# A change to a kernel

A Trainium2 kernel in raw Bass. Each change is traced through the code before it is run; then its result is given, and at the end why.

## The inputs

From the reference program:

~~~python
kernel_name = 'mk_sandwich_d1_jaxref_r2_826f98'
_drawn_inputs = setup_inputs
def setup_inputs(seed: int=0):
    np.random.seed(seed)
    _w = jnp.asarray
    def _L0_attn_setup():
        import math
        import jax, jax.numpy as jnp
        import numpy as np
        N_HEAD = 16
        STEP_DIM = 4
        def _make_mask(T):
            m = jnp.tril(jnp.ones((T, T), dtype=jnp.float32))
            cols = jnp.arange(T)
            keep_col = cols % STEP_DIM != STEP_DIM - 1
            return m * keep_col[None, :].astype(jnp.float32)
        key = jax.random.key(seed)
        ks = jax.random.split(key, 9)
        B, T, C = (2, 1024, 512)
        s = 1.0 / math.sqrt(C)
        return {'x': jax.random.normal(ks[0], (B, T, C), dtype=jnp.float32), 'Wq': jax.random.normal(ks[1], (C, C), dtype=jnp.float32) * s, 'bq': jnp.zeros((C,), dtype=jnp.float32), 'Wk': jax.random.normal(ks[2], (C, C), dtype=jnp.float32) * s, 'bk': jnp.zeros((C,), dtype=jnp.float32), 'Wv': jax.random.normal(ks[3], (C, C), dtype=jnp.float32) * s, 'bv': jnp.zeros((C,), dtype=jnp.float32), 'Wp': jax.random.normal(ks[4], (C, C), dtype=jnp.float32) * s, 'bp': jnp.zeros((C,), dtype=jnp.float32)}
    _L0_attn_in = _L0_attn_setup()
    def _L0_ffn_setup():
        import jax, jax.numpy as jnp
        import numpy as np
        NUM_OPS, B, T, D = (8, 8, 256, 512)
        key = jax.random.key(seed)
        k1, k2, k3, k4 = jax.random.split(key, 4)
        x = jax.random.normal(k1, (B, T, D), dtype=jnp.float32)
        W = jax.random.normal(k2, (NUM_OPS, D, D), dtype=jnp.float32) * 0.02
        b = jnp.zeros((NUM_OPS, D), dtype=jnp.float32)
        logits = 0.001 * jax.random.normal(k3, (NUM_OPS,), dtype=jnp.float32)
        u = jax.random.uniform(k4, (NUM_OPS,), dtype=jnp.float32, minval=1e-06, maxval=1.0 - 1e-06)
        return {'x': x, 'W': W, 'b': b, 'logits': logits, 'u': u}
    _L0_ffn_in = _L0_ffn_setup()
    _d = {'L0_attn_x': _L0_attn_in['x'], 'L0_attn_Wq': _L0_attn_in['Wq'], 'L0_attn_bq': _L0_attn_in['bq'], 'L0_attn_Wk': _L0_attn_in['Wk'], 'L0_attn_bk': _L0_attn_in['bk'], 'L0_attn_Wv': _L0_attn_in['Wv'], 'L0_attn_bv': _L0_attn_in['bv'], 'L0_attn_Wp': _L0_attn_in['Wp'], 'L0_attn_bp': _L0_attn_in['bp'], 'L0_ffn_W': _L0_ffn_in['W'], 'L0_ffn_b': _L0_ffn_in['b'], 'L0_ffn_logits': _L0_ffn_in['logits'], 'L0_ffn_u': _L0_ffn_in['u']}
    _x0 = _d['L0_attn_x']
    _d['L0_attn_x'] = jax.random.normal(jax.random.fold_in(jax.random.key(seed), 1), (4, 2048, 512), dtype=_x0.dtype)
    del _x0
    return _d
def setup_inputs(seed=0):
    import zlib
    import numpy as np
    out = dict(_drawn_inputs(seed))
    spreads = {'L0_attn_bq': (0.0, 0.1),
     'L0_attn_bk': (0.0, 0.1),
     'L0_attn_bv': (0.0, 0.1),
     'L0_attn_bp': (0.0, 0.1),
     'L0_ffn_b': (0.0, 0.1)}
    factors = {}
    for name, (base, spread) in spreads.items():
        noise = np.random.default_rng([zlib.crc32(name.encode()), seed]).standard_normal(out[name].shape)
        drawn = base * np.exp(spread * noise) if base else spread * noise
        out[name] = jnp.asarray(drawn.astype(out[name].dtype))
    for name, factor in factors.items():
        out[name] = (out[name] * factor).astype(out[name].dtype)
    return out
~~~

## The kernel

This version passes the check below. Parts that the changes do not touch are left out, as marked.

~~~python
import concourse.bass as bass
from concourse import mybir
from contextlib import ExitStack
def chunks(w):
    out, at = [], 0
    while w - at > 512:
        n = min(512, w - at - 96)
        out.append((at, n))
        at += n
    out.append((at, w - at))
    return out
def most_chunks(j):
    return max(len(chunks(384 * j + 96 * (r + 1))) for r in range(4))
def width(j, sb):
    return (512, 512, 344, 176)[max(sb - 3 * j + 1, 0)]
def p_blocks(NB, NJ):
    buf, first, before, held = {}, {}, {}, {}
# ... lines 18 to 31 left out
class Order:
    LONG = ((15, 20, 26, 27), (40, 40, 31, 35), (51, 51, 41, 42), (63, 57, 46, 58))
    AHEAD, QK, ROW, V, FINISH, EACH = 45, 25, 30, 25, 12, 6
    SWITCH = 100
    LAG = {"pe": 150, "act": 250, "dve": 220, "gp": 200, "sp": 2600, "hbm": 0}
    ENGINES = "pe", "act", "dve", "gp", "sp", "hbm"
# ... lines 38 to 54 stand in the diff
        return whole + [3 * j + 1, 3 * j + 2] * self.narrow_added(u, g)
    def sum_blocks(self, u, g):
        j = u % self.NJ
# ... lines 58 to 79 stand in the diff
        if not self.BATCH or k or u == 0:
            return [(r, r + 1) for r in range(4)]
        return [(0, 4)]
# ... lines 83 to 85 left out
        self.NJ, self.NU = NJ, NB * NJ
# ... lines 87 to 111 left out
        _, lists, self.bank, self.emptier, self.times = min(plans, key=lambda plan: plan[0])
        self.pe, self.act, self.dve, self.gp, self.sp, self.hbm = (lists[e] for e in self.ENGINES)
    def add(self, engine, rank, ns, name, needs=(), takes=()):
        self.steps[engine, *name] = (rank, ns, needs, takes)
# ... lines 116 to 124 left out
    def startup(self):
        add = self.add
# ... lines 127 to 140 left out
        for n, at in enumerate((-89, -100, -1.9, -1.85, 0.1)):
# ... lines 142 to 147 left out
        for n, at in enumerate((-87, -1.8, 0.2)):
# ... lines 149 to 153 left out
        for n, at in ((1, -60), (0, -59.5)):
# ... lines 155 to 157 left out
        for n, at in ((2, -1.5), (3, 0.3), (4, 0.4)):
            add("act", at, 2000, ("whigh", n), [("dve", "scales", 2 if n == 4 else 1)])
            add("dve", at, 2400, ("wlow", n), [("act", "whigh", n)])
        add("dve", 0.3, 500, ("fold", 0), [("hbm", "land", "b"), ("dve", "wlow", 1, 0)])
        add("pe", 0.3, 3500, ("fold",), [("dve", "fold", 0), ("act", "centre", 3), ("dve", "wlow", 0, 3)], [("psW", ("dve", "fold", 1))])
        add("dve", 0.3, 600, ("fold", 1), [("pe", "fold"), ("hbm", "land", "b")])
# ... lines 164 to 171 stand in the diff
        r0, r1 = self.batch(k, u, r)
        if r == r1 - 1:
            self.add("gp", rank, 600, ("rstd", k, u, r0), [("dve", "stats", k, u, i) for i in range(r0, r1)] + [("dve", "consts")])
        done = ("gp", "rstd", k, u, r0)
# ... lines 176 to 186 left out
    def turn(self, k, u, r, rank, after, before=()):
        add = self.add
# ... lines 189 to 193 left out
    def emptying(self, job):
        return ("dve", "join", 1 if job[0] == "p" else 3, *job[1:]) if job[0] in "pf" else ("act", "evac", job)
    def project(self, job, rank, n, ns, needs):
# ... lines 197 to 203 stand in the diff
            return
        self.add("act", rank, ns, ("evac", job), [("pe", "proj", job, 3)],
                 [("SC2", ("gp", "rest", job))] if job[0] in "qk" else [])
    def front(self, u):
        add, NJ, j = self.add, self.NJ, u % self.NJ
# ... lines 209 to 216 left out
        for mt in range(4):
            for which in "kq":
                job = (which, u, mt)
# ... lines 220 to 236 left out
    def attend(self, u):
        add, j = self.add, u % self.NJ
        last = 3 * j + 2
        for g in range(4):
# ... lines 241 to 253 left out
            add("sp", s - 0.2, 1300, ("shift", u, g), [("sp", "turn_m", u, g)]
                + [("pe", "score", u - 1, g, 3 * ((u - 1) % self.NJ) + 2, a) for a in range(4) if u])
            blocks = self.sum_blocks(u, g)
            for sb in range(last + 1):
# ... lines 258 to 276 stand in the diff
                if sb in self.added(u, g):
# ... lines 278 to 289 stand in the diff
                w = 512 if sb == "acc" else width(j, sb)
                if sb == "acc":
                    was = self.added(u, g)[-1]
# ... lines 293 to 299 stand in the diff
                before = [("pe", "sum", u, g, sb)]
            add("dve", s + 0.95, 1600, ("invert", u, g), before
# ... lines 302 to 308 left out
        if sb in self.sum_blocks(u, g):
            return "pe", "sum", u, g, sb
        return ("pe", "sum", u, g, "acc") if sb == 0 else (self.adder_on(u, g, sb, a), *self.adder(u, g, sb, a))
    def finish(self, u):
        add, s = self.add, 4 * u + 4
        for r in range(4):
            at = self.place(s, self.FINISH + self.EACH * r)
            n = 4 * u + r
# ... lines 317 to 329 stand in the diff
        left = {key: len(set(step[2])) for key, step in self.steps.items()}
        lists = {e: [] for e in self.ENGINES}
# ... lines 332 to 338 left out
        bank, emptier, held = {}, {}, [(None, None)] * self.BANKS
# ... lines 340 to 401 left out
        for key, step in self.steps.items():
# ... lines 403 to 462 left out
    def wait_ge(self, sem, value):
        if self.seen.get(sem.name, 0) < value:
            self.e.wait_ge(sem, value)
            self.seen[sem.name] = value
def sandwich_block(nc, x, Wq, Wk, Wv, bias, Wp, bp, Wf, bf, logits, uni, cf, cb, out):
    F32 = mybir.dt.float32
    F16 = mybir.dt.float16
# ... lines 470 to 474 left out
    AX = mybir.AxisListType
    RMAX = bass.bass_isa.ReduceOp.max
    NB, T, C = x.shape
    H, D = 16, 32
    NJ = T // 512
    NU = NB * NJ
    MW = 176
    T0 = (0, 168, 336)
# ... lines 483 to 486 left out
    with ctx:
        def sb(name, shape, dt):
            return ctx.enter_context(nc.sbuf_tensor(name, shape, dt))
# ... lines 490 to 493 left out
        V = sb("V", [128, 3 * NJ, 512], F32)
# ... lines 495 to 499 left out
        QKH = sb("QKH", [128, 2, 512], F16)
# ... lines 501 to 503 left out
        P = sb("P", [128, 4, 4, 512], F32)
        OTH = sb("OTH", [128, 4, 512], F16)
# ... lines 506 to 526 stand in the diff
        NHALF = sb("NHALF", [128, 4], F32)
        NM = sb("NM", [128, 2, 2, 4], F32)
        BIA = sb("BIA", [128, 3, 4], F32)
# ... lines 530 to 544 stand in the diff
        IDB = CB[:, 0:128]
        MASKM = CB[:, 128:640]
# ... lines 547 to 554 stand in the diff
            return ctx.enter_context(nc.semaphore(name))
# ... lines 556 to 563 stand in the diff
        d_w = [sem(f"d_w{n}") for n in range(5)]
        d_x = [sem(f"d_x{r}") for r in range(4)]
        d_r = [sem(f"d_r{i}") for i in range(3)]
        d_o = [sem(f"d_o{i}") for i in range(4)]
        d_qk = {w: [sem(f"d_{w}{m}") for m in range(4)] for w in "qk"}
        d_m = [sem(f"d_m{g}") for g in range(4)]
        d_h = sem("d_h")
        d_t = [sem(f"d_t{r}") for r in range(4)]
        d_f = [sem(f"d_f{i}") for i in range(2)]
        PARTS = (((0, 126, 0), (126, 2, 126)), ((0, 1, 128), (1, 126, 129), (127, 1, 255)),
# ... lines 574 to 580 stand in the diff
            for s in steps:
                name, n = signals(s)
# ... lines 583 to 586 left out
        PE = counted(order.pe, lambda s: {
            "proj": ("w", int(s[0] == "proj" and s[2] == 3)), "fold": ("w", 1), "allmax": ("x", 1), "allspread": ("x", 1), "peak": ("m", 1),
            "score": ("qk", 1), "pv": ("pv", 1), "sum": ("u", 1)}[s[0]])
        AC = counted(order.act, lambda s: ({"q": ("q", 2), "k": ("q", 1), "v": ("v", 1)}[s[1][0]] if s[0] == "evac" else
# ... lines 591 to 599 stand in the diff
            "olow": ("o", 1)}[s[0]])
        staged = max(DV[s] for s in (("wlow", 0, 3), ("wlow", 1, 3), ("wlow", 2)))
        q_job = [s[1] for s in order.act if s[0] == "high"]
        q_slot = {s: n for n, s in enumerate(q_job)}
        t_was, held = {}, {}
# ... lines 605 to 611 left out
        p_buf, p_acc, p_prev = p_blocks(NB, NJ)
        def bank(*step):
            return acc[:, order.bank[step], :]
        def emptied(engine, *step):
# ... lines 616 to 619 left out
            if step[0] == "evac":
                return {"q": a_q, "k": a_q, "v": a_v}[step[1][0]], AC[step]
# ... lines 622 to 628 stand in the diff
            return XP[:, n, :, :] if n < 2 else XF[:, n - 2, :, :].rearrange("p (l k) n -> p l (k n)", l=2)
        def yx(u, r):
            n = 4 * u + r
            return YX[:, n % 3, :] if n < 4 * NU - 1 else XR[:, 0, :]
        def resid(u, r):
            return XR[:, (4 * u + r) % 3, :] if u < NU - 1 else XB[:, r, :]
        def resid_in(u, r):
            n = 4 * u + r
            return (d_r[n % 3], 16 * (n // 3 + 1)) if u < NU - 1 else (d_x[r], 16 * (len(PARTS[r]) * NU + 1))
        def summed(u, g, sb_, a):
# ... lines 639 to 646 stand in the diff
        def turned_m(u, g):
            return d_h, 16 * (m_slot[u, g] + 1)
        def normed(k, u, r):
            step = ("norm", k, u, r)
# ... lines 651 to 667 left out
        def _(e):
# ... lines 669 to 672 left out
            for s in order.sp:
# ... lines 674 to 736 left out
                elif kind == "shift":
# ... lines 738 to 742 left out
                    for l in range(2):
                        e.dma_start(QST[96 + l:97 + l, 4 * g:4 * g + 4, :], MROW[16 * l:16 * l + 16, :]).then_inc(d_m[g], 16)
                elif kind == "turn_m":
                    u, g = s[1:]
                    n = 4 * u + g
# ... lines 748 to 754 stand in the diff
                    if u == NU - 1:
                        sp.wait_ge(g_p, GP["low", 1, u, r])
                    else:
                        sp.wait_ge(d_o[n % 3], 16 * (n // 3))
                    e.dma_start(resid(u, r), rows(x, u, r)).then_inc(resid_in(u, r)[0], 16)
# ... lines 760 to 769 left out
        def _(e):
            gp = Lean(e)
            for s in order.gp:
# ... lines 773 to 782 left out
                elif kind == "low":
# ... lines 784 to 788 left out
                    e.tensor_tensor(half[:, 1, :], src, half[:, 0, :], ALU.subtract).then_inc(g_p, 1)
                elif kind == "rest":
                    job = s[1]
                    i, n = q_slot[job] % 2, 384 if job[0] == "k" else 512
                    gp.wait_ge(a_h, AC["high", job])
# ... lines 794 to 808 stand in the diff
                    e.tensor_tensor(OTL[:, g, :], SC[:, 1, :], OTH[:, g, :], ALU.subtract).then_inc(g_o, 1)
        @block.scalar
        def _(e):
            ac = Lean(e)
            factor = None
            for s in order.act:
# ... lines 815 to 863 left out
                elif kind == "evac":
# ... lines 865 to 868 left out
                    if name in "qk":
# ... lines 870 to 873 left out
                        if which:
                            e.activation(SC[:, 2, 0:n], ps[:, 0:n], ACT.Identity, bias=BIS[:, 1, i:i + 1],
                                         scale=CO[:, 1:2]).then_inc(a_q, 1)
                        else:
                            v4 = SC[:, 2, :].rearrange("p (g f) -> p g f", f=4)
                            e.activation(v4[:, :, 0:3], ps[:, 0:384].rearrange("p (g f) -> p g f", f=3), ACT.Identity,
                                         bias=BIS[:, 0, i:i + 1], scale=CO[:, 0:1]).then_inc(a_q, 1)
                            e.activation(v4[:, :, 3:4], ps[:, 384:512].rearrange("p (g f) -> p g f", f=1), ACT.Identity,
                                         bias=BIS[:, 0, i:i + 1], scale=CO[:, 0:1]).then_inc(a_q, 1)
# ... lines 883 to 888 left out
                elif kind == "high":
                    job = s[1]
                    at, n = q_slot[job], 384 if job[0] == "k" else 512
                    ac.wait_ge(a_q, AC["evac", job])
                    if at > 1:
                        was, wu, wm = q_job[at - 2]
                        ac.wait_ge(d_qk[was][wm], 48 * (wu + 1))
                    e.activation(QKH[:, at % 2, 0:n], SC[:, 2, 0:n], ACT.Copy).then_inc(a_h, 1)
# ... lines 897 to 908 stand in the diff
                    t0 = T0[sb_ - 3 * j] if sb_ >= 3 * j else 0
                    if factor is None:
# ... lines 911 to 917 stand in the diff
                        if was[2] in order.sum_blocks(*was[:2]):
                            ac.wait_ge(p_u, PE["sum", *was])
                        elif was[2] == 0:
                            ac.wait_ge(p_u, PE["sum", *was[:2], "acc"])
# ... lines 922 to 925 left out
                    e.activation(P[:, p_buf[u, g, sb_], a, t0:512], bank(*step)[:, t0:512], ACT.Exp,
                                 scale=factor).then_inc(a_e, 1)
# ... lines 928 to 934 left out
        def _(e):
# ... lines 936 to 938 left out
            for s in order.dve:
                kind = s[0]
                if kind == "consts":
                    e.memset(ONES[:, :], 1.0).then_inc(v_c, 1)
                    e.memset(NHALF[:, :], -0.5).then_inc(v_c, 1)
# ... lines 944 to 952 stand in the diff
                    e.max(g8(3), g8(0)).then_inc(v_p, 1)
                    dv.wait_ge(v_p, at + 1)
                    e.tensor_scalar(g8(4), g8(0), G8[0:1, 3, 0:1], None, ALU.subtract, ALU.bypass).then_inc(v_p, 1)
# ... lines 956 to 965 left out
                elif kind == "stats":
                    k, u, r = s[1:]
# ... lines 968 to 975 stand in the diff
                    else:
                        dv.wait_ge(v_j, DV["join", 1, u, r])
                    at = DV[s] - 4
                    e.bn_stats(STA[:, k // 2, r, :], rows_of(k, u, r)[0]).then_inc(v_ln, 1)
                    dv.wait_ge(v_ln, at + 1)
                    e.bn_aggr(MV[:, k // 2, r, :], STA[:, k // 2, r, :]).then_inc(v_ln, 1)
# ... lines 982 to 987 stand in the diff
                    dv.wait_ge(*scaled(k, u, r))
                    e.tensor_scalar(o, i, MV[:, k // 2, r, 0:1], RR[:, k, 1, r:r + 1], ALU.subtract, ALU.mult).then_inc(v_n, 1)
                elif kind == "join":
# ... lines 991 to 996 stand in the diff
                            dv.wait_ge(d_o[0], 16 * len(range(0, 4 * NU - 4, 3)))
                        elif n > 2:
                            dv.wait_ge(v_j, DV["join", 3, *divmod(n - 3, 4)])
# ... lines 1000 to 1002 left out
                    e.scalar_tensor_tensor(out=o, in0=bank("proj", ("p" if k == 1 else "f", u, r), 0),
                                           scalar=RR[:, k, 1, r:r + 1], in1=other, op0=ALU.mult, op1=ALU.add).then_inc(v_j, 1)
# ... lines 1005 to 1010 left out
                elif kind == "peak":
# ... lines 1012 to 1015 left out
                    if ci == len(chunks(384 * j + 96 * (r + 1))) - 1:
                        dv.wait_ge(d_cb, 16)
                        ps = bank(*s)[:, 0:n]
                        e.tensor_tensor_reduce(out=ps, in0=ps, in1=MASKM[:, 512 - n:512], scale=1.0, scalar=-3.0e38,
                                               op0=ALU.add, op1=ALU.max, accum_out=maxima(u, g)[:, r, a, ci:ci + 1]
                                               ).then_inc(v_m, 1)
                        continue
                    e.tensor_reduce(maxima(u, g)[:, r, a, ci:ci + 1], bank(*s)[:, 0:n], AX.X, ALU.max).then_inc(v_m, 1)
# ... lines 1024 to 1030 stand in the diff
                        dv.wait_ge(*emptied(*order.emptier[s]))
# ... lines 1032 to 1053 stand in the diff
                    buf, acc, h = p_buf[u, g, sb_], p_acc[u, g], slice(a0, a0 + n)
                    t0 = T0[sb_ - 3 * j] if sb_ >= 3 * j else 0
                    dv.wait_ge(*made(u, g, sb_, a0, n))
                    dv.wait_ge(*made(u, g, 0, a0, n))
# ... lines 1058 to 1175 left out
                elif kind == "fold" and s[1] == 0:
                    dv.wait_ge(d_b, BIAS)
                    e.tensor_copy(BVB, BIA[:, 2, :].rearrange("p (k o) -> p k o", o=1).broadcast_to([128, 4, 128])
                                  ).then_inc(v_f, 1)
                elif kind == "fold" and s[1] == 1:
                    dv.wait_ge(p_w, PE["fold",])
                    dv.wait_ge(d_bp, 16)
                    e.tensor_tensor(BP, BP, bank("fold"), ALU.add).then_inc(v_f, 1)
                elif kind == "fold":
# ... lines 1185 to 1191 stand in the diff
                    e.reciprocal(RC[:, c], CO[:, 3 + n:4 + n]).then_inc(v_f, 1)
# ... lines 1193 to 1214 stand in the diff
            for s in order.pe:
                kind = s[0]
                if order.emptier.get(s):
                    pe.wait_ge(*emptied(*order.emptier[s]))
                if kind == "proj":
                    job, kt = s[1:]
# ... lines 1221 to 1227 stand in the diff
                        ops = WH[:, 1, kt, c], WL[:, 1, kt, c], XTH[:, kt, 0:384], XTL[:, kt, 0:384]
                    elif name == "v":
# ... lines 1230 to 1235 left out
                    if kt == 0:
# ... lines 1237 to 1244 left out
                        else:
                            pe.wait_ge(*turned(2, u, i))
                            pe.wait_ge(v_w, DV["wlow", 4])
                    if name == "p" and u == NU - 1:
                        pe.wait_ge(g_o, GP["olow", u, kt])
# ... lines 1250 to 1259 stand in the diff
                    pe.wait_ge(d_cf, 16)
                    pe.wait_ge(v_p, max([DV["wmax", n] for n in ((0, 1), (2, 3), (4,))[s[1]]] + [DV["bmax",]]))
                    c = WMC[s[1]][2]
                    e.matmul(bank(*s)[0:c.stop - c.start, 0:128], WM[:, c], IDF, start=True, stop=True).then_inc(p_x, 1)
# ... lines 1264 to 1282 left out
                elif kind == "score":
                    u, g, sb_, a = s[1:]
                    j, h = u % NJ, 4 * g + a
                    dg = sb_ - 3 * j
                    t0 = T0[dg] if dg >= 0 else 0
                    pe.wait_ge(g_k, 1)
                    if u:
# ... lines 1290 to 1297 stand in the diff
                elif kind == "pv":
                    u, g, sb_ = s[1:]
                    j = u % NJ
                    t0 = T0[sb_ - 3 * j] if sb_ >= 3 * j else 0
                    first, last = sb_ == 0, sb_ == 3 * j + 2
# ... lines 1303 to 1310 left out
                elif kind == "sum":
                    u, g, sb_ = s[1:]
                    j = u % NJ
                    blocks = order.sum_blocks(u, g)
                    if sb_ == "acc":
                        buf, t0 = p_acc[u, g], 0
                        for a in range(4):
                            pe.wait_ge(*summed(u, g, order.added(u, g)[-1], a))
                    else:
                        buf, t0 = p_buf[u, g, sb_], T0[sb_ - 3 * j] if sb_ >= 3 * j else 0
# ... lines 1321 to 1327 left out
def kernel(**inputs):
# ... lines 1329 to 1335 left out
    def give(name, a):
        arrays[f"in_{name}_dram"] = a
        args.append(nc.dram_tensor(f"in_{name}_dram", a.shape, _mybir.dt.from_np(a.dtype), kind="ExternalInput").ap())
    bias = _np.zeros((128, 3, 4), _np.float32)
# ... lines 1340 to 1353 left out
    for i, t0 in enumerate((0, 168, 336)):
# ... lines 1355 to 1359 left out
    args.append(nc.dram_tensor("out_0_dram", shape, _mybir.dt.float32, kind="ExternalOutput").ap())
# ... lines 1361 to 1363 left out
~~~

## The check

Each version is built for the chip and then run in the instruction-level simulator with its race detector on. The run must end, and the outputs must be finite and agree with the reference within bounds. A version can fail by a data race, a semaphore race, a deadlock, NaN or inf, wrong values, a read of memory that it has not written, or a refusal by the build. The simulator fills memory that was never written with NaN and refuses most reads of bytes that still belong to an earlier tile.

## Change 1, to the kernel above

~~~diff
--- before.py
+++ after.py
@@ -38,17 +38,18 @@
     ROUNDS, WINDOWS = 6, (20000, 30000, 45000, 60000)
     BANKS = 8
     TOGETHER, PATIENCE = 2, 0
-    EXP = 0.833, 93
+    EXP = 0.833, 52
     MOST = {"psX": 2, "psW": 2, "psP": 4, "psM": 3, "psS": 4, "psO": 2, "psU": 2, "psH": 2}
-    TURNS = {"open": 1, "SC2": 1, "QKH": 2, "XP0": 1, "XP1": 1, "XTF": 2, "MHL": 2, "MROW": 1,
+    TURNS = {"open": 1, "SC2": 1, "QKH": 2, "XP0": 1, "XP1": 1, "XTF": 2, "MHL": 1, "MROW": 1,
              "XR": 3, "SC": 1}
-    MASK, NARROW, SQUARE, BATCH, QUADS = False, True, True, True, 2
-    ONPE = (0, 4, 7, 8)
-    ADDED_BY_DVE = ((2, 3), (2, 6), (3, 3), (3, 7))
+    MASKED = (False,) * 4
+    NARROW = (True,) * 4
+    BATCH, QUADS = True, 2
+    ONPE = (0, 4, 6, 7)
     def on_pe(self, u, g, sb):
         return sb >= self.ONPE[u % self.NJ]
     def narrow_added(self, u, g):
-        return self.NARROW and not (u == self.NU - 1 and g == 3)
+        return self.NARROW[u % self.NJ]
     def added(self, u, g):
         j = u % self.NJ
         whole = [s for s in range(1, 3 * j + 1) if not self.on_pe(u, g, s)]
@@ -58,22 +59,18 @@
         whole = [s for s in range(1, 3 * j + 1) if self.on_pe(u, g, s)]
         if self.narrow_added(u, g):
             return whole + ["acc"]
-        return whole + (["acc"] if j else [0]) + [3 * j + 1, 3 * j + 2]
+        return whole + (["acc"] if self.added(u, g) else [0]) + [3 * j + 1, 3 * j + 2]
     def adders(self, u, g, sb):
         j = u % self.NJ
-        if sb > 3 * j:
-            return [("dve", 0, 4)]
         if u == self.NU - 1 and g > 1:
             return [("gp", 0, 2), ("dve", 2, 2)] if g == 2 else [("dve", 0, 2), ("dve", 2, 2)]
-        if (j, sb) in self.ADDED_BY_DVE:
-            return [("dve", 0, 2), ("dve", 2, 2)]
         return [("gp", a, self.QUADS) for a in range(0, 4, self.QUADS)]
     def adder(self, u, g, sb, a):
         return [("add", u, g, sb, a0) for who, a0, n in self.adders(u, g, sb) if a0 <= a < a0 + n][0]
     def added_heads(self, u, g, sb, a):
         return [n for who, a0, n in self.adders(u, g, sb) if a0 == a][0]
-    def masked_by_dve(self, u, g, sb):
-        return self.MASK and sb >= 3 * (u % self.NJ)
+    def masked_by_dve(self, u, sb):
+        return self.MASKED[u % self.NJ] and sb >= 3 * (u % self.NJ)
     def adder_on(self, u, g, sb, a):
         return [who for who, a0, n in self.adders(u, g, sb) if a0 <= a < a0 + n][0]
     def batches(self, k, u):
@@ -164,8 +161,9 @@
         for n in range(2):
             add("dve", 0.5 + 0.2 * n, 5600, ("fold", 2, n), [("dve", "fold", 2, 0) if n else ("dve", "fold", 1), ("dve", "wlow", 3 + n), ("dve", "scales", 1 + n)])
     def moments(self, k, u, r, rank, after):
-        if k % 2 and self.SQUARE:
-            self.add("act", rank, 690, ("square", k, u, r), after)
+        if k % 2:
+            self.add("dve", rank, 620, ("bias", k, u, r), after + [("dve", "fold", 2, k // 2)])
+            self.add("act", rank, 575, ("square", k, u, r), [("dve", "bias", k, u, r)])
             self.add("dve", rank, 130, ("stats", k, u, r), [("act", "square", k, u, r)])
         else:
             self.add("dve", rank, 1060, ("stats", k, u, r), after)
@@ -197,7 +195,7 @@
         early = job[0] == "p" and job[1] == self.NU - 1
         for kt in range(4):
             before = [("pe", "proj", job, kt - 1)] if kt else needs
-            self.add("pe", rank, 3 * n / 2.4 + (220 if kt == 3 and job[0] in "pf" else 10), ("proj", job, kt),
+            self.add("pe", rank, 3 * n / 2.4 + 10, ("proj", job, kt),
                      before + [("gp", "olow", job[1], kt)] * early,
                      [] if kt else [("psP" if job[0] in "pf" else "psW", self.emptying(job))] + [("open", ("pe", "proj", job, 3))] * (not early))
         if job[0] in "pf":
@@ -258,19 +256,19 @@
                 at = s + sb / (last + 1)
                 w = width(j, sb)
                 exps = [("act", "exp", u, g, sb, a) for a in range(4)]
-                masked = sb >= 3 * j
+                masked = self.masked_by_dve(u, sb)
                 for a in range(4):
-                    add("pe", at, w / 2.4 + (85 if masked and not self.MASK else 4), ("score", u, g, sb, a),
+                    add("pe", at, w / 2.4 + (85 if sb >= 3 * j and not masked else 4), ("score", u, g, sb, a),
                         [("sp", "shift", u, g), ("sp", "kcopy")],
                         [("psS", ("act", "exp", u, g, sb, a))])
                     was = self.P_WAS.get((u, g, sb))
                     held = [("dve", "wlow", n, 3) for n in range(2)] + [("dve", "wlow", 2)]
                     if was:
                         held = [("pe", "pv", *was), self.last_use(*was, a)]
-                    add("act", at, self.EXP[0] * w + self.EXP[1], ("exp", u, g, sb, a), [("pe", "score", u, g, sb, a)] + held)
-                if masked and self.MASK:
-                    add("dve", at, 830, ("mask", u, g, sb), exps)
-                    exps = [("dve", "mask", u, g, sb)]
+                    if masked:
+                        add("dve", at, 255, ("mask", u, g, sb, a), [("pe", "score", u, g, sb, a), ("hbm", "land", "b")])
+                    add("act", at, self.EXP[0] * w + self.EXP[1], ("exp", u, g, sb, a),
+                        [("dve", "mask", u, g, sb, a) if masked else ("pe", "score", u, g, sb, a)] + held)
                 add("pe", at + 0.01, 1.75 * w + 60, ("pv", u, g, sb),
                     exps + [("pe", "pv", u, g, sb - 1)] * (sb > 0) + [("act", "evac", ("v", u, a)) for a in range(3)],
                     [] if sb else [("psO", ("dve", "out", u, g))])
@@ -278,12 +276,10 @@
                     i = self.added(u, g).index(sb)
                     for who, a0, n in self.adders(u, g, sb):
                         before = [("pe", "pv", u, g, 0)]
-                        if masked and self.MASK and not j:
-                            before.append(("dve", "mask", u, g, 0))
                         if i:
                             was = self.added(u, g)[i - 1]
                             before = [(self.adder_on(u, g, was, a), *self.adder(u, g, was, a)) for a in range(a0, a0 + n)]
-                        done = [("dve", "mask", u, g, sb)] if masked and self.MASK else [("act", "exp", u, g, sb, a) for a in range(a0, a0 + n)]
+                        done = [("act", "exp", u, g, sb, a) for a in range(a0, a0 + n)]
                         add(who, at, 142 + 2.12 * n * w if who == "gp" else 100 + 1.04 * n * w, ("add", u, g, sb, a0), done + before)
             before = []
             for sb in blocks:
@@ -293,7 +289,7 @@
                     done = [(self.adder_on(u, g, was, a), *self.adder(u, g, was, a)) for a in range(4)]
                     at = 3 * j if 3 * j + 1 in blocks else last
                 else:
-                    done = [("dve", "mask", u, g, sb)] if sb >= 3 * j and self.MASK else [("act", "exp", u, g, sb, a) for a in range(4)]
+                    done = [("act", "exp", u, g, sb, a) for a in range(4)]
                     at = sb
                 add("pe", s + at / (last + 1) + 0.02, 1.65 * w + 60, ("sum", u, g, sb), done + before,
                     [] if before else [("psU", ("dve", "invert", u, g))])
@@ -317,13 +313,13 @@
             last = u == self.NU - 1
             add("sp", at - 0.5, 650, ("load_r", u, r), [("gp", "low", 1, u, r)] if last else [("sp", "load_e")],
                 [] if last else [("XR", ("sp", "store", u, r))])
-            self.project(("p", u, r), at - 0.1, 512, 590, [("dve", "fold", 2, 1)] + [("gp", "olow", u, g) for g in range(4) if not last]
+            self.project(("p", u, r), at - 0.1, 512, 590, [("dve", "wlow", 3)] + [("gp", "olow", u, g) for g in range(4) if not last]
                          + ([("sp", "store", *divmod(n - 6, 4))] if n == 4 * self.NU - 1 else
                             [("dve", "join", 3, *divmod(n - 3, 4))] if n > 2 else []))
             self.moments(1, u, r, at, [("pe", "proj", ("p", u, r), 3)])
             self.moments(2, u, r, at, [("dve", "join", 1, u, r)])
             self.turn(2, u, r, at, [(self.normer(2, u), "norm", 2, u, r)])
-            self.project(("f", u, r), at, 512, 590, [("sp", "turn", 2, u, r), ("dve", "wlow", 4), ("dve", "fold", 2, 1)])
+            self.project(("f", u, r), at, 512, 590, [("sp", "turn", 2, u, r), ("dve", "wlow", 4)])
             self.moments(3, u, r, at, [("pe", "proj", ("f", u, r), 3)])
             add("sp", at, 650, ("store", u, r), [("dve", "join", 3, u, r)])
     def run(self):
@@ -506,21 +502,16 @@
         OTL = sb("OTL", [128, 4, 512], F16)
         YX = sb("YX", [128, 3, 512], F32)
         XR = sb("XR", [128, 3, 512], F32)
-        R3 = sb("R3", [128, 2, 512], BF16)
-        ONB = sb("ONB", [128, 128], BF16)
-        RC = sb("RC", [128, 2], F32)
-        EC = sb("EC", [128, 2], F32)
-        BM = sb("BM", [128, 2], F32)
+        BR = sb("BR", [128, 2, 512], F32)
         CM = sb("CM", [128, 2, 4], F32)
         IDF = YX[:, 1, 256:384]
         ON8 = YX[0:8, 1, 384:512]
         CB = sb("CB", [128, 128 + 512 + 3 * MW], BF16)
         ONES = sb("ONES", [128, 32], F32)
-        MP = sb("MP", [128, 2 * 16 * sum(most_chunks(j) for j in range(NJ))], F32)
-        MHL = sb("MHL", [128, 2, 128], F16)
+        MP = sb("MP", [128, 2 * 16 * sum(most_chunks(j) for j in range(1, NJ))], F32)
+        MHL = sb("MHL", [128, 128], F16)
         MROW = sb("MROW", [128, 128], F16)
         SQ = sb("SQ", [128, 2, 4], F32)
-        VOID = sb("VOID", [128, 512], BF16)
         STA = sb("STA", [128, 2, 4, 6], F32)
         MV = sb("MV", [128, 2, 4, 2], F32)
         RR = sb("RR", [128, 4, 2, 4], F32)
@@ -530,15 +521,13 @@
         BIS = sb("BIS", [128, 2, 4], F32)
         WM = sb("WM", [128, 8], F32)
         WMA = sb("WMA", [128, 8], F32)
-        WX = sb("WX", [8, 1], F32)
-        WARM = sb("WARM", [128, 1], F32)
+        TINY = sb("TINY", [128, 16], F32)
+        RC, EC, BM, EX, BD, SS = (TINY[:, c] for c in (slice(0, 2), slice(2, 4), slice(4, 6), slice(6, 8), slice(8, 11), slice(11, 14)))
+        WX, WARM = TINY[0:8, 14:15], TINY[:, 15:16]
         WD = sb("WD", [8, 8], F32)
         PW = sb("PW", [128, 8], F32)
-        BD = sb("BD", [128, 3], F32)
         SW = sb("SW", [128, 8], F32)
-        SS = sb("SS", [128, 3], F32)
         CO = sb("CO", [128, 8], F32)
-        EX = sb("EX", [128, 2], F32)
         G8 = XR[0:1, 0, 0:80].rearrange("p (k n) -> p k n", n=8)
         GI = XR[0:1, 1, 0:8].bitcast(U32)
         g8 = lambda k: G8[0:1, k, :]
@@ -547,8 +536,7 @@
         MASKT = [CB[:, 640 + MW * i:640 + MW * (i + 1)] for i in range(3)]
         stage = [P[:, 0, :, :], P[:, 1, :, :], P[:, 2, :, :], V[:, 3:7, :], V[:, 7:11, :]]
         BVB = YX[:, 2, :].rearrange("p (k n) -> p k n", k=4)
-        ROUND = YX[0:65, 1, 0:256].bitcast(BF16)
-        BP, BF = V[:, 11, :], YX[:, 0, :]
+        BP, BF = BR[:, 0, :], BR[:, 1, :]
         acc = ctx.enter_context(nc.psum_tensor("acc", [128, 8, 512], F32))
         order = Order(NB, NJ)
         def sem(name):
@@ -556,8 +544,8 @@
         p_x, p_w, p_m, p_qk, p_pv, p_u = (sem(n) for n in ("p_x", "p_w", "p_m", "p_qk", "p_pv", "p_u"))
         a_p, a_w, a_n, a_c, a_h, a_e, a_o, a_s, a_q, a_v, a_z = (
             sem(n) for n in ("a_p", "a_w", "a_n", "a_c", "a_h", "a_e", "a_o", "a_s", "a_q", "a_v", "a_z"))
-        v_p, v_c, v_w, v_f, v_ln, v_n, v_m, v_s, v_o, v_t, v_j, v_z, v_k = (
-            sem(n) for n in ("v_p", "v_c", "v_w", "v_f", "v_ln", "v_n", "v_m", "v_s", "v_o", "v_t", "v_j", "v_z", "v_k"))
+        v_p, v_c, v_w, v_f, v_ln, v_n, v_m, v_s, v_o, v_t, v_j, v_z, v_k, v_b = (
+            sem(n) for n in ("v_p", "v_c", "v_w", "v_f", "v_ln", "v_n", "v_m", "v_s", "v_o", "v_t", "v_j", "v_z", "v_k", "v_b"))
         g_k, g_ln, g_p, g_q, g_s, g_o = (sem(n) for n in ("g_k", "g_ln", "g_p", "g_q", "g_s", "g_o"))
         d_k, d_cf, d_cb, d_lg, d_lu, d_b, d_bp, d_bf = (
             sem(n) for n in ("d_k", "d_cf", "d_cb", "d_lg", "d_lu", "d_b", "d_bp", "d_bf"))
@@ -574,7 +562,7 @@
                  ((0, 2, 256), (2, 126, 258)), ((0, 128, None),))
         WMC = ((slice(0, 2), slice(2, 4), slice(0, 4)), (slice(4, 6), slice(6, 7), slice(4, 7)),
                (slice(7, 8), None, slice(7, 8)))
-        READY, FOLDED = 8, (14, 26)
+        READY, FOLDED = 6, (7, 12)
         BIAS = 16
         def counted(steps, signals):
             total, value = {}, {}
@@ -591,9 +579,9 @@
                                            {"load_b": (None, 0), "choose": ("p", 4), "whigh": ("w", 1), "exp": ("e", 1),
                                             "ohigh": ("o", 1), "square": ("s", 1), "high": ("h", 1), "cast": ("c", 1), "norm": ("n", 2), "centre": ("z", 4)}[s[0]]))
         DV = counted(order.dve, lambda s: {
-            "choose": ("p", 4 if s[-1] else 2), "consts": ("c", 8), "wmax": ("p", 1), "bmax": ("p", 3),
+            "choose": ("p", 4 if s[-1] else 2), "consts": ("c", 6), "wmax": ("p", 1), "bmax": ("p", 3),
             "allmax": ("p", 2), "scales": ("p", (16, 12, 6)[s[-1]] if s[0] == "scales" else 0), "wlow": ("w", 1),
-            "fold": ("f", 12 if s[0] == "fold" and len(s) > 2 else 1), "join": ("j", 1), "centre": ("z", 2), "stats": ("ln", 1 if s[0] == "stats" and s[1] % 2 else 4), "norm": ("n", 1),
+            "fold": ("f", 5 if s[0] == "fold" and len(s) > 2 else 1), "join": ("j", 1), "centre": ("z", 2), "stats": ("ln", 1 if s[0] == "stats" and s[1] % 2 else 4), "bias": ("b", 1), "norm": ("n", 1),
             "peak": ("m", 1), "peaks": ("m", 3), "mask": ("k", 1), "add": ("s", 1), "invert": ("o", 3), "out": ("t", 1)}[s[0]])
         GP = counted(order.gp, lambda s: {
             "kconst": ("k", 1), "rstd": ("ln", 1), "low": ("p", 1), "rest": ("q", 1), "add": ("s", 1),
@@ -622,7 +610,9 @@
             return a_e, AC[step]
         def maxima(u, g):
             n = most_chunks(u % NJ)
-            at = 32 * sum(most_chunks(j) for j in range(u % NJ)) + 16 * n * (g % 2)
+            if u % NJ == 0:
+                return maxima(u + NJ - 1, g)[:, :, :, 0:1]
+            at = 32 * sum(most_chunks(j) for j in range(1, u % NJ)) + 16 * n * (g % 2)
             return MP[:, at:at + 16 * n].rearrange("p (r a c) -> p r a c", r=4, a=4)
         def halves(k, u, r):
             n = order.half(k, u, r)
@@ -639,8 +629,6 @@
             step = order.adder(u, g, sb_, a)
             return (v_s, DV[step]) if order.adder_on(u, g, sb_, a) == "dve" else (g_s, GP[step])
         def made(u, g, sb_, a0=0, n=4):
-            if order.masked_by_dve(u, g, sb_):
-                return v_k, DV["mask", u, g, sb_]
             return a_e, max(AC["exp", u, g, sb_, a] for a in range(a0, a0 + n))
         def scaled(k, u, r):
             return g_ln, GP["rstd", k, u, order.batch(k, u, r)[0]]
@@ -748,7 +736,7 @@
                     sp.wait_ge(v_m, DV["peaks", u, g])
                     if n:
                         sp.wait_ge(d_m[(n - 1) % 4], 32 * ((n - 1) // 4 + 1))
-                    e.dma_start_transpose(MROW[:, :].rearrange("p (o n) -> p o n", o=1), MHL[:, n % 2, :]).then_inc(d_h, 16)
+                    e.dma_start_transpose(MROW[:, :].rearrange("p (o n) -> p o n", o=1), MHL[:, :]).then_inc(d_h, 16)
                 elif kind == "load_r":
                     u, r = s[1:]
                     n = 4 * u + r
@@ -794,15 +782,16 @@
                     e.tensor_tensor(QKL[:, i, 0:n], SC[:, 2, 0:n], QKH[:, i, 0:n], ALU.subtract).then_inc(g_q, 1)
                 elif kind == "add":
                     u, g, sb_, a0 = s[1:]
-                    n = order.added_heads(u, g, sb_, a0)
+                    j, n = u % NJ, order.added_heads(u, g, sb_, a0)
                     buf, acc, h = p_buf[u, g, sb_], p_acc[u, g], slice(a0, a0 + n)
+                    t0 = T0[sb_ - 3 * j] if sb_ >= 3 * j else 0
                     gp.wait_ge(*made(u, g, sb_, a0, n))
                     gp.wait_ge(p_pv, PE["pv", u, g, 0])
                     at = order.added(u, g).index(sb_)
                     if at:
                         for a in range(a0, a0 + n):
                             gp.wait_ge(*summed(u, g, order.added(u, g)[at - 1], a))
-                    e.tensor_tensor(P[:, acc, h, :], P[:, acc, h, :], P[:, buf, h, :], ALU.add).then_inc(g_s, 1)
+                    e.tensor_tensor(P[:, acc, h, t0:512], P[:, acc, h, t0:512], P[:, buf, h, t0:512], ALU.add).then_inc(g_s, 1)
                 elif kind == "olow":
                     u, g = s[1:]
                     gp.wait_ge(a_o, AC["ohigh", u, g])
@@ -897,12 +886,19 @@
                 elif kind == "square":
                     k, u, r = s[1:]
                     job = ("p" if k == 1 else "f", u, r)
-                    ac.wait_ge(p_w, PE["proj", job, 3])
+                    ac.wait_ge(v_b, DV["bias", k, u, r])
                     if u:
                         ac.wait_ge(v_ln, DV["stats", k, u - 1, r])
-                    if AC[s] > 1:
-                        ac.wait_ge(a_s, AC[s] - 1)
-                    e.activation(VOID[:, :], bank("proj", job, 0), ACT.Square, accum_out=SQ[:, k // 2, r:r + 1]).then_inc(a_s, 1)
+                    if k == 1:
+                        n = 4 * u + r
+                        if n == 4 * NU - 1:
+                            ac.wait_ge(d_o[0], 16 * len(range(0, 4 * NU - 4, 3)))
+                        elif n > 2:
+                            ac.wait_ge(v_j, DV["join", 3, *divmod(n - 3, 4)])
+                    else:
+                        ac.wait_ge(g_p, GP["low", 2, u, r])
+                    e.activation(yx(u, r) if k == 1 else resid(u, r), bank("proj", job, 0), ACT.Square, scale=512.0 ** -0.5,
+                                 accum_out=SQ[:, k // 2, r:r + 1]).then_inc(a_s, 1)
                 elif kind == "exp":
                     u, g, sb_, a = s[1:]
                     j, step = u % NJ, ("score", *s[1:])
@@ -911,7 +907,10 @@
                         ac.wait_ge(v_p, DV["scales", 0])
                         factor = e.alloc_register("factor")
                         e.reg_load(factor, EX[0:1, 1:2].bitcast(I32))
-                    ac.wait_ge(p_qk, PE[step])
+                    if order.masked_by_dve(u, sb_):
+                        ac.wait_ge(v_k, DV["mask", u, g, sb_, a])
+                    else:
+                        ac.wait_ge(p_qk, PE[step])
                     was = p_prev.get((u, g, sb_))
                     if was:
                         ac.wait_ge(p_pv, PE["pv", *was])
@@ -944,9 +943,7 @@
                     e.memset(ON8, 1.0).then_inc(v_c, 1)
                     e.memset(WM[:, :], 0.0).then_inc(v_c, 1)
                     e.memset(MP[:, :], -3.0e38).then_inc(v_c, 1)
-                    e.memset(ONB[:, :], 1.0).then_inc(v_c, 1)
-                    e.memset(R3[:, :, :], 0.0).then_inc(v_c, 1)
-                    e.memset(MHL[:, :, :], 0.0).then_inc(v_c, 1)
+                    e.memset(MHL[:, :], 0.0).then_inc(v_c, 1)
                 elif kind == "choose" and s[1] == 0:
                     at = DV[s] - 2
                     dv.wait_ge(d_lg, 16)
@@ -968,8 +965,8 @@
                     if k % 2:
                         dv.wait_ge(a_s, AC["square", k, u, r])
                         dv.wait_ge(v_f, FOLDED[k // 2])
-                        e.scalar_tensor_tensor(out=RR[:, k, 0, r:r + 1], in0=SQ[:, k // 2, r:r + 1], scalar=1.0 / 512,
-                                               in1=EC[:, k // 2:k // 2 + 1], op0=ALU.mult, op1=ALU.add).then_inc(v_ln, 1)
+                        e.tensor_scalar(RR[:, k, 0, r:r + 1], SQ[:, k // 2, r:r + 1], EC[:, k // 2:k // 2 + 1], None,
+                                        ALU.add, ALU.bypass).then_inc(v_ln, 1)
                         continue
                     if k == 0:
                         dv.wait_ge(d_x[r], 16 * len(PARTS[r]) * (u + 1))
@@ -982,6 +979,12 @@
                     dv.wait_ge(v_ln, at + 2)
                     e.tensor_scalar(RR[:, k, 0, r:r + 1], MV[:, k // 2, r, 1:2], EPS, XS ** -2, ALU.add, ALU.mult).then_inc(v_ln, 1)
                     e.tensor_scalar(NM[:, k // 2, 0, r:r + 1], MV[:, k // 2, r, 0:1], -1.0, None, ALU.mult, ALU.bypass).then_inc(v_ln, 1)
+                elif kind == "bias":
+                    k, u, r = s[1:]
+                    job = ("p" if k == 1 else "f", u, r)
+                    dv.wait_ge(p_w, PE["proj", job, 3])
+                    dv.wait_ge(v_f, FOLDED[k // 2])
+                    e.tensor_tensor(bank("proj", job, 0), bank("proj", job, 0), BR[:, k // 2, :], ALU.add).then_inc(v_b, 1)
                 elif kind == "norm":
                     k, u, r = s[1:]
                     i, o = rows_of(k, u, r)
@@ -991,6 +994,7 @@
                     k, u, r = s[1:]
                     n = 4 * u + r
                     dv.wait_ge(*scaled(k, u, r))
+                    dv.wait_ge(a_s, AC["square", k, u, r])
                     if k == 1:
                         dv.wait_ge(*resid_in(u, r))
                         if n == 4 * NU - 1:
@@ -1024,7 +1028,6 @@
                 elif kind == "peaks":
                     u, g = s[1:]
                     j, n, at = u % NJ, 4 * u + g, DV[s] - 3
-                    i = n % 2
                     dv.wait_ge(v_m, at)
                     mx = bank(*s)[:, 256:272].rearrange("p (r a) -> p r a", a=4)
                     if order.emptier[s]:
@@ -1032,22 +1035,20 @@
                     e.tensor_reduce(bank(*s)[:, 256:272],
                                     maxima(u, g).rearrange("p r a c -> p (r a) c"), AX.X, ALU.max).then_inc(v_m, 1)
                     dv.wait_ge(v_m, at + 1)
-                    if n > 1:
-                        dv.wait_ge(*turned_m(*divmod(n - 2, 4)))
-                    high, low = (MHL[:, i, 16 * l:16 * l + 16].rearrange("p (a r) -> p r a", r=4) for l in range(2))
+                    if n:
+                        dv.wait_ge(*turned_m(*divmod(n - 1, 4)))
+                    high, low = (MHL[:, 16 * l:16 * l + 16].rearrange("p (a r) -> p r a", r=4) for l in range(2))
                     e.tensor_scalar(high, mx, -1.0 / SM, None, ALU.mult, ALU.bypass).then_inc(v_m, 1)
                     dv.wait_ge(v_m, at + 2)
                     e.scalar_tensor_tensor(out=low, in0=mx, scalar=-1.0 / SM, in1=high, op0=ALU.mult, op1=ALU.subtract
                                            ).then_inc(v_m, 1)
                 elif kind == "mask":
-                    u, g, sb_ = s[1:]
-                    i = sb_ - 3 * (u % NJ)
-                    part = P[:, p_buf[u, g, sb_], :, T0[i]:T0[i] + MW]
-                    for a in range(4):
-                        dv.wait_ge(a_e, AC["exp", u, g, sb_, a])
+                    u, g, sb_, a = s[1:]
+                    step, i = ("score", *s[1:]), sb_ - 3 * (u % NJ)
+                    part = bank(*step)[:, T0[i]:T0[i] + MW]
+                    dv.wait_ge(p_qk, PE[step])
                     dv.wait_ge(d_cb, 16)
-                    e.tensor_tensor(part, part, MASKT[i].rearrange("p (o n) -> p o n", o=1).broadcast_to([128, 4, MW]),
-                                    ALU.min).then_inc(v_k, 1)
+                    e.tensor_tensor(part, part, MASKT[i], ALU.add).then_inc(v_k, 1)
                 elif kind == "add":
                     u, g, sb_, a0 = s[1:]
                     j, n = u % NJ, order.added_heads(u, g, sb_, a0)
@@ -1185,7 +1186,7 @@
                     n = s[2]
                     at = (2, 14)[n]
                     c = slice(n, n + 1)
-                    b = (BP, BF)[n][0:65, :]
+                    b = (BP, BF)[n]
                     dv.wait_ge(v_p, DV["scales", 1 + n])
                     if n:
                         dv.wait_ge(d_bf, 16)
@@ -1193,22 +1194,11 @@
                     dv.wait_ge(v_f, at + 1)
                     e.scalar_tensor_tensor(out=EC[:, c], in0=RC[:, c], scalar=EPS, in1=RC[:, c], op0=ALU.mult,
                                            op1=ALU.mult).then_inc(v_f, 1)
-                    e.tensor_reduce(BM[0:65, c], b, AX.X, ALU.add).then_inc(v_f, 1)
+                    e.tensor_reduce(BM[:, c], b, AX.X, ALU.add).then_inc(v_f, 1)
                     dv.wait_ge(v_f, at + 3)
-                    e.tensor_scalar(BM[0:65, c], BM[0:65, c], 1.0 / 512, None, ALU.mult, ALU.bypass).then_inc(v_f, 1)
+                    e.tensor_scalar(BM[:, c], BM[:, c], 1.0 / 512, None, ALU.mult, ALU.bypass).then_inc(v_f, 1)
                     dv.wait_ge(v_f, at + 4)
-                    e.tensor_scalar(b, b, BM[0:65, c], RC[0:65, c], ALU.subtract, ALU.mult).then_inc(v_f, 1)
-                    at += 5
-                    for row in (0, 32, 64):
-                        dv.wait_ge(v_f, at)
-                        e.tensor_copy(R3[row:row + 1, n, :], b[row:row + 1, :]).then_inc(v_f, 1)
-                        at += 1
-                        if row < 64:
-                            dv.wait_ge(v_f, at)
-                            e.tensor_copy(ROUND, b).then_inc(v_f, 1)
-                            dv.wait_ge(v_f, at + 1)
-                            e.tensor_tensor(b, b, ROUND, ALU.subtract).then_inc(v_f, 1)
-                            at += 2
+                    e.tensor_scalar(b, b, BM[:, c], RC[:, c], ALU.subtract, ALU.mult).then_inc(v_f, 1)
         @block.tensor
         def _(e):
             pe = Lean(e)
@@ -1221,7 +1211,6 @@
                     name, u, i = job
                     c = slice(128 * i, 128 * i + 128)
                     o = bank("proj", job, 0)[:, 0:384 if name == "k" else 512]
-                    bias = {"p": 0, "f": 1}.get(name)
                     if name == "q":
                         ops = WH[:, 0, kt, c], WL[:, 0, kt, c], XTH[:, kt, :], XTL[:, kt, :]
                     elif name == "k":
@@ -1250,10 +1239,7 @@
                     lh, ll, rh, rl = ops
                     e.matmul(o, lh, rh, start=kt == 0, stop=False)
                     e.matmul(o, ll, rh, start=False, stop=False)
-                    i = e.matmul(o, lh, rl, start=False, stop=kt == 3 and bias is None)
-                    if kt == 3 and bias is not None:
-                        pe.wait_ge(v_f, FOLDED[1])
-                        i = e.matmul(o, ONB[0:65, :], R3[0:65, bias, :], start=False, stop=True)
+                    i = e.matmul(o, lh, rl, start=False, stop=kt == 3)
                     if kt == 3:
                         i.then_inc(p_w, 1)
                 elif kind == "allmax":
@@ -1290,8 +1276,8 @@
                         pe.wait_ge(d_k, 16 * (NJ - 1))
                     pe.wait_ge(d_m[g], 32 * (u + 1))
                     i = e.matmul(bank(*s)[:, t0:512], KST[0:98, h, 128 * sb_:128 * sb_ + 128], QST[0:98, h, t0:512],
-                                 start=True, stop=dg < 0 or order.MASK)
-                    if dg >= 0 and not order.MASK:
+                                 start=True, stop=dg < 0 or order.masked_by_dve(u, sb_))
+                    if dg >= 0 and not order.masked_by_dve(u, sb_):
                         pe.wait_ge(d_cb, 16)
                         i = e.matmul(bank(*s)[:, t0:t0 + MW], IDB, MASKT[dg], start=False, stop=True)
                     i.then_inc(p_qk, 1)
~~~

### Trace

**Step 1. Hunks in order.**
- Order constants: `EXP`, `TURNS["MHL"]` 2 to 1, `MASKED`/`NARROW` tuples, `ONPE`, and `ADDED_BY_DVE` dropped.
- `sum_blocks`/`adders`: blocks above `3*j` may go to gpsimd; `masked_by_dve(u, sb)` loses `g`.
- `moments`: new `("dve","bias",k,u,r)` before `square`; `stats` stays after `square`.
- `project`: timing; "p" and "f" needs lose `("dve","fold",2,1)`.
- `attend`: mask per head in PSUM, before exp.
- SBUF: `R3`, `ONB`, `VOID` removed; `BR` added; small tensors packed in `TINY`; `MP` and `MHL` smaller; `BP, BF` now in `BR`.
- Semaphores: `v_b` added; `READY` 8 to 6; `FOLDED` (14, 26) to (7, 12); `counted` gives a `fold 2` step 5 instead of 12.
- `maxima` aliases j=0; `made` simplified; `turn_m` reads single `MHL`.
- gpsimd `add` narrowed to `t0:512`.
- `square` waits on `v_b`, writes `yx`/`resid`; `exp` may wait on `v_k`.
- DVE: `consts`, `stats`, new `bias`, `join` wait, `peaks`, `mask`, `fold 2`.
- PE: bias matmul gone; score stop flag.

**Step 2. `consts` count.** The removed memsets are `ONB` and `R3`; the `MHL` one is rewritten with one increment. Two fewer: 8 becomes 6, and both `"consts": ("c", 6)` and `READY` say 6. Agreed.

**Step 3. `TINY`.** Columns 0:2, 2:4, 4:6, 6:8 are `RC, EC, BM, EX`; 8:11 and 11:14 are `BD, SS`; 14:15 is `WX` on 8 partitions; 15:16 is `WARM`. They are disjoint. `EX[0:1, 1:2]` is column 7, still one fp32 word. `RC[:, c]` with `c = slice(n, n+1)` still indexes inside the view.

**Step 4. SBUF space.** Added per partition: `BR` 4096 bytes. Removed: `R3` 2048, `ONB` 256, `VOID` 1024, half of `MHL` 256. `MP` loses `32 * most_chunks(0)` words; `chunks(384)` is one chunk, so 128 bytes. The small tensors hold 8+8+8+8+12+12+4+4 = 64 bytes, equal to `TINY`. Net growth is about 384 bytes, less any padding saved. Several allocation lines are left out, so the total cannot be formed; no refusal can be shown.

**Step 5. `bias` operands.** `e.tensor_tensor(bank, bank, BR[:, k // 2, :], ALU.add)` reads one PSUM and one SBUF input and writes fp32 PSUM. The Trainium skill's page "PSUM — Partial Sum Buffer" permits one PSUM tensor input on VectorE and 4-byte writes, so it is legal. It waits for `PE["proj", job, 3]` and `FOLDED[k // 2]`. The bank is then read by ACT after `v_b`, and by DVE `join` after `dv.wait_ge(a_s, AC["square", k, u, r])`, which keeps ACT and DVE out of the same bank together. That pair is ordered.

**Step 6. Who advances `v_f`?** Only `fold` steps carry "f" in DVE's `counted` dictionary. `fold 0` does one `tensor_copy`: `v_f` = 1. `fold 1` does one `tensor_tensor`: `v_f` = 2. These start the value for the first `fold 2`.

**Step 7. `("fold", 2, 0)` by hand.** `at = (2, 14)[n]` gives 2.
- `reciprocal(RC...)`: 3. Wait `at + 1` = 3 is met.
- `EC`: 4.
- `tensor_reduce(BM)`: 5. Wait `at + 3` = 5 is met.
- `tensor_scalar(BM)`: 6. Wait `at + 4` = 6 is met.
- final `tensor_scalar(b)`: 7.

Five increments match the new count, and `FOLDED[0]` = 7 agrees.

**Step 8. `("fold", 2, 1)` by hand.** Is the start value updated too? The line `at = (2, 14)[n]` stands in the hunk as unchanged context, so `at` is 14. The 14 was right when the first `fold 2` made twelve increments, namely five plus the three `R3` copies and four `ROUND` operations: 2 + 12 = 14. All seven of those are deleted.

Now `v_f` is 7 on entry. The waits on `v_p` and `d_bf` come first, then `e.reciprocal(RC[:, c], ...)` raises `v_f` to 8. The next line is `dv.wait_ge(v_f, at + 1)`, a wait for 15. The remaining four increments of this step lie behind that wait on the same DVE stream, and even they would bring `v_f` only to 12. No other printed step signals "f". The wait cannot be met.

**Step 9. Could a different order or the Lean wrapper rescue it?** `Lean.wait_ge` skips only where `self.seen.get(sem.name, 0)` is already at least the value. Before this point the DVE's own waits on `v_f` reach 6, or 7 if a `bias` for k=1 was placed earlier through `FOLDED[0]`. Neither hides 15. The schedule gives `("fold", 2, 1)` a dependence on `("fold", 2, 0)`, so the entry value is 7 on every plan. A `bias` for k=3 needs `("dve", "fold", 2, 1)` and cannot come first.

**Step 10. What stalls behind it?** DVE issues nothing more, so `EC`'s second column, `BF`'s scaling and all later DVE steps are missing. `bias` for k=3 never signals `v_b`, ACT's `square` for it waits, `rstd` never receives its `stats`, and stores of the final rows never follow. The run cannot end.

**Step 11. Can another fault come before?** `MHL` single: `peaks` waits `turned_m(*divmod(n - 1, 4))` for n ≥ 1, which covers the earlier transpose's read. `maxima` for j=0 returns column 0 of the j=3 region; both use the same shape `[128, 4, 4, ·]`, its users are DVE `peak` and `peaks`, and MP is filled by the memset. The `peak` lines that order reuse are partly left out, but the first block's use follows `consts`.

gpsimd `add` uses `t0:512` on both operands, matching what `exp` writes from `t0`, so no unwritten part of `P` is read. With `j = 0` and `ONPE[0] = 0`, the wide list is empty and `added` is the narrow pair 1, 2; `T0` gives 168 and 336.

`square` for k=1 writes `YX` slots, where `IDF`, `ON8` and `BVB` lived. It follows `bias`, hence `v_f` ≥ 7, which is after the `fold` matmul that precedes `fold 1`, and after `scales 1`; this does not cover the third round's reads of `IDF` and `ON8` (`allmax 2`, `allspread 2`), which likely stand before the `proj` and `bias` it follows in PE's and DVE's own lists. `BF` has left slot 0. For k=3 it writes `resid(u, r)` after `g_p` of `low 2`. `MASKED` is all False, so the rewritten mask path never runs. No earlier fault appears in the printed lines.

**Step 12. Forecast.** The stale 14 in `at = (2, 14)[n]` is a certain fault on every schedule: DVE waits for `v_f` ≥ 15 when it holds 8 and nobody else can raise it. Possible rivals, SBUF space or a race in unseen lines, are unsupported. The expected failure is a hang at the second `fold 2` step.

Verdict before the run: it deadlocks (chance of passing: 2 in 100).

### Result

The version deadlocked.

~~~text
DeadlockException: Deadlock detected!
simulate(): machine quiescent with 53 timeline(s) still parked — deadlock:
  core 0 I-12640: parked on SemWait { wait: SyncWait { sync_type: semaphore, id: 120, ant_name: Some("v_f"), wait_mode: sem_ge_imm, wait_value: Some(15), wait_reg: None }, receive_overhead_ns: 7 }
  core 0 I-1833: parked on SemWait { wait: SyncWait { sync_type: semaphore, id: 111, ant_name: Some("a_e"), wait_mode: sem_ge_imm, wait_value: Some(30), wait_reg: None }, receive_overhead_ns: 8 }
  core 0 I-195: parked on SemWait { wait: SyncWait { sync_type: semaphore, id: 134, ant_name: Some("g_q"), wait_mode: sem_ge_imm, wait_value: Some(11), wait_reg: None }, receive_overhead_ns: 0 }
  core 0 I-20175: parked on SemWait { wait: SyncWait { sync_type: semaphore, id: 123, ant_name: Some("v_m"), wait_mode: sem_ge_imm, wait_value: Some(61), wait_reg: None }, receive_overhead_ns: 29 }
[cut]
~~~

## Trying a fix

Step 8 already finds it: the parked wait for `v_f` at 15 is `at + 1` from the stale 14 in `at = (2, 14)[n]`, while `v_f` stands at 8. The second start value has to be 7, matching `FOLDED[0]`; the message's list is cut.

~~~diff
--- before.py
+++ after.py
@@ -1185,5 +1185,5 @@
                 elif kind == "fold":
                     n = s[2]
-                    at = (2, 14)[n]
+                    at = (2, 7)[n]
                     c = slice(n, n + 1)
                     b = (BP, BF)[n]
~~~

With 7 as the start, the second `fold 2` waits for 8, 10 and 11, each raised by its own preceding instructions, and ends at 12, which `FOLDED[1]` names. The remaining risk is a fault that the hang hid: `square` now writes `YX` and residual slots, `maxima` shares a region, and waits in left-out lines are unseen. SBUF space is no longer in doubt, since the build reached simulation. A pass is likely. Chance of passing: 80 in 100.

The patched version passed the check.

The run confirms that `at = (2, 7)[n]` ends the deadlock and that the simulator finds no second fault behind it; the patched version was not run on a chip. The patch cures the fault: the waits become 8, 10 and 11, each within reach of its own step. It gives up no overlap and no part of the change. `FOLDED` already held 12, and no other printed start value needs mending. No run tested the other hunks alone.

## Why change 1 failed

The deciding rule comes from the code: a wait for a count needs that many increments issued ahead of it on its own stream or by another engine. Before the change the start value 14 was 2 + 12, exactly what the first `fold 2` step left in `v_f`, so the second step's waits were met.

A chip would hang too: the Trainium skill's page "Debugging Trainium Hangs" lists unsatisfiable semaphore waits as a cause (not run).

The trace in hindsight. The forecast was right, and by the true cause. Step 8 decided it; step 7 had supplied the entry value by counting five increments, and step 9 showed that `Lean` could not skip the wait. The space sum of 384 bytes in step 4 recounts correctly, but the total rested on left-out allocations; the build reached the simulator, which settles that doubt. Step 11 rested partly on left-out `peak` lines; the patched version, which differs from the failing one in the one number, shows no fault there in the simulator.

To carry over. When a change adds or deletes increments of a semaphore, recount every hard-coded start value and wait count that comes after them on that semaphore, in unchanged lines too, as well as the counts and totals that the change did update.
